# A change to a kernel

A Trainium2 kernel in raw Bass for eight cores. Each change is traced through the code before it is run; then its result is given, and at the end why.

## The inputs

From the reference program:

~~~python
kernel_name = 'mk_seq_postln_d1_jaxref_r8_e93d8a'
~~~

The reference program's inputs, by name, type and shape, before any split over the cores:

~~~text
L0_attn_x: float32 [2, 2048, 128]
L0_attn_W_in: float32 [128, 512]
L0_attn_conv_w: float32 [256, 1, 4]
L0_attn_conv_b: float32 [256]
L0_attn_W_x: float32 [256, 33]
L0_attn_A_log: float32 [256, 16]
L0_attn_D_param: float32 [256]
L0_attn_dt_bias: float32 [256]
L0_attn_W_out: float32 [256, 128]
L0_ffn_w_gate: float32 [352, 128]
L0_ffn_w_up: float32 [352, 128]
L0_ffn_w_down: float32 [128, 352]
~~~

## The kernel

This version passes the check below. Parts that the changes do not touch are left out, as marked.

~~~python
from contextlib import ExitStack
import concourse.bass as bass
from concourse import mybir
F32 = mybir.dt.float32
BF16 = mybir.dt.bfloat16
ALU = mybir.AluOpType
ACT = mybir.ActivationFunctionType
AX_X = mybir.AxisListType.X
P = 128
DM = 128
NH = 2
DI = NH * P
NS = 16
NTAP = 4
HALO = NTAP - 1
FI = 352
FJ = -(-FI // P)
FP = FJ * P
QB = 16
WCOLS = 2 * FP + FI
EPS = 1e-5
LOGIT_MAX = 40.0
MAGIC = float(2 ** 22)
LEAST = 1.5 * MAGIC
SHRINK = 1.0 - 2.0 ** -22
N_CORES = 8
T = 512
N_PRE_T = 3 * T
LEN = (T, 2 * T, T)
N_PRE = len(LEN) - 1
SEG = N_PRE
OFF = tuple(sum(LEN[:c]) for c in range(N_PRE + 1))
PIECES = tuple(n // T for n in LEN)
ALL_T = sum(LEN)
TT = T // P
GROUPS = tuple((t, t + 1) for t in range(TT))
Q_FIRST = tuple(lo * FI // QB for lo, _ in GROUPS)
VEC_STATES = ((12, 14), (0, 3, 6, 9, 12))
AT_CONV = (0, 13)
AT_Z = (1, 1)
AT_R = (4, 2)
AT_LESS = (8, 5)
AT_LESS2 = (10, 7)
AT_SILU = (5, 2)
AT_DT = (9, 5)
AT_MID = (10, 7)
AT_THIRD = (11, 9)
AT_CLAMP = (6, 3)
AT_SOFTPLUS = (10, 6)
AT_LAG = 11
AT_U = (11, 10)
AT_ZERO = 11
AT_TURN = 13
AT_KEEP = 1
FFN_ORDER = (0, 1, 2, 0, 0, 3, 1, 1, 2, 2, 0, 0, 3, 0, 0, 3, 1, 1, 0, 1, 0, 1, 0, 2, 3, 2, 1, 2,
             1, 2, 1, 3, 3, 2, 3, 2, 2, 0, 3, 0, 3, 0, 3, 0, 1, 0, 1, 1, 1, 2, 1, 2, 0, 2, 3, 0,
             3, 0, 3, 2, 1, 2, 1, 3, 1, 3, 2, 2, 3, 2, 3, 3, 0, 1, 0, 1, 2, 2, 3, 3, 3)
N_WEIGHT = 8
N_WIDE = N_WEIGHT // 2
N_BROW = 4
N_BWIDE = 2
N_CROW = 3
N_PROD = 3
N_H = 3
V_PROD = ((NS - 2, 1), (NS - 1, 0), (NS - 1, 1))
N_SPLIT = 3
ROWS = N_SPLIT * 2 * NS
LOOK = 2
LAG = 2
C_LATE = 1
WARM_UP = 9
WARM_HEAD = 20
WARM_X = (16, 0, 0, 0)
WARM_H = (4, 2, 2, 0)
QSTEPS = 8
Q_ABS = 5
PACK = {}
# ... lines 78 to 80 left out
PACK_COLS = sum(w for _, w in PACK.values())
def is_vec(c, s):
    return s in VEC_STATES[c]
def drives(c, s, half=NH - 1):
    done = sum(t < s + (half == NH - 1) for t in VEC_STATES[c]) * PIECES[c]
    return sum(len(VEC_STATES[b]) * PIECES[b] for b in range(c)) + done + (half < NH - 1)
def weighed(c, s, half=NH - 1):
    done = sum(t not in VEC_STATES[c] for t in range(s + (half == NH - 1))) * PIECES[c]
    return sum((NS - len(VEC_STATES[b])) * PIECES[b] for b in range(c)) + done + (half < NH - 1)
def sums(c, s, half=NH - 1):
    return NH * (c * NS + s) + half + 1
def last_vec(c, s):
    return max(((b, t) for b in range(N_PRE) for t in VEC_STATES[b] if (b, t) < (c, s)), default=None)
def mamba_ffn_program(nc, x_pre, x_seg, x_rows, pack, taps, w_in_d, w_out_d, w_ffn, out):
    ctx = ExitStack()
    with ctx:
        def sb(name, shape, dt=F32):
            return ctx.enter_context(nc.sbuf_tensor(name, shape, dt))
        def bank(name):
            return ctx.enter_context(nc.psum_tensor(name, [P, T], F32))
        def sem(name):
            return ctx.enter_context(nc.semaphore(name))
        packed = sb("packed", [P, PACK_COLS])
        def param(name, *shape):
            at, width = PACK[name]
            t = packed[:, at:at + width]
            return t.rearrange("p (h n) -> p h n", h=NH) if shape else t
        conv_bias, dt_b, d_skip, valid, ident, pick = (param(n) for n in ("conv_b", "dt_bias", "D", "valid", "eye", "pick"))
        a_log, w_x = param("A_log", NH), param("W_x", NH)
        w_in = sb("w_in", [P, 2 * DI])
        taps_bc = sb("taps_bc", [P, DI, NTAP])
        w_conv = sb("w_conv", [P, NTAP, DI])
        w_valid = sb("w_valid", [P, N_PRE_T // T, NH, 2 * NS])
# ... lines 114 to 123 left out
        seg_t = sb("seg_t", [P, HALO + T])
        xc = sb("xc", [P, NH, ALL_T])
        silu_z = sb("silu_z", [P, NH, T])
        pick_row = sb("pick_row", [ROWS, 2 * NS], BF16)
        neg_eye = sb("neg_eye", [(N_SPLIT - 1) * 2 * NS, 2 * NS], BF16)
        bc_rest = sb("bc_rest", [4 * NS, T])
        bc_parts = sb("bc_parts", [ROWS, ALL_T], BF16)
# ... lines 131 to 134 left out
        acc = sb("acc", [P, N_PRE, NH, NS])
# ... lines 136 to 156 left out
        def tokens(c, piece=None):
            if piece is None:
                return slice(OFF[c], OFF[c] + LEN[c])
            return slice(OFF[c] + piece * T, OFF[c] + (piece + 1) * T)
        def h_at(s, halves):
            return lag[:, halves, s % N_H * T:(s % N_H + 1) * T]
        def prod_at(s, halves):
            return dt[:, halves, s % N_PROD * T:(s % N_PROD + 1) * T]
        def c_row_at(s):
            return xc[:, 0, s % N_CROW * T:(s % N_CROW + 1) * T]
        def weight_at(c, s, half):
            if PIECES[c] == 2:
                return weight[:, s % N_WIDE * 2 + half]
            return weight[:, s % N_WEIGHT, half * T:(half + 1) * T]
        kd_banks = ctx.enter_context(nc.psum_tensor("kd_banks", [P, 4, T], F32))
        row_banks = ctx.enter_context(nc.psum_tensor("row_banks", [P, 4, T], F32))
        def wide(banks, first):
            return banks[:, first:first + 2].rearrange("p b t -> p (b t)")
        d_banks = kd_banks[:, 2:4]
        d_bank = [kd_banks[:, 2 + half] for half in range(NH)]
        b_bank = [row_banks[:, i] for i in range(N_BROW)]
        k_bank = [kd_banks[:, i] for i in range(2)]
        conv_bank = [k_bank, [wide(kd_banks, 0), wide(kd_banks, 2)], k_bank]
        r_bank = [k_bank[0], wide(kd_banks, 0), k_bank[0]]
        bc_bank = [k_bank[1], wide(kd_banks, 2), k_bank[1]]
        zero_bank = [b_bank[3], wide(kd_banks, 0)]
        def piece_of(bank, piece):
            return bank[:, piece * T:(piece + 1) * T]
        def row_bank(c, s):
            return wide(row_banks, s % N_BWIDE * 2) if PIECES[c] == 2 else b_bank[s % N_BROW]
        seg_b_bank, seg_c_bank = b_bank[0:2], b_bank[2:4]
        y_bank = k_bank
        tile_first, tile_second = (*d_bank, *b_bank[2:4]), (*b_bank[0:2], *k_bank)
        first_banks, second_banks = ([banks[lo:hi] for lo, hi in GROUPS] for banks in (tile_first, tile_second))
        def tile_at(banks, g, first=0):
            n = GROUPS[g][1] - GROUPS[g][0]
            return banks[:, first * n * P:(first + 1) * n * P]
# ... lines 194 to 216 left out
        xc_ready = sem("xc_ready")
        z_done = sem("z_done")
        z_ready = sem("z_ready")
        r_done = sem("r_done")
        bc_done = sem("bc_done")
        pick_ready = sem("pick_ready")
        neg_ready = sem("neg_ready")
        w_valid_ready = sem("w_valid_ready")
        bc_part = sem("bc_part")
        bc_high = sem("bc_high")
        bc_mid = sem("bc_mid")
        bc_ready = sem("bc_ready")
# ... lines 229 to 232 left out
        lag_ready = sem("lag_ready")
        u_ready = sem("u_ready")
        b_rep = sem("b_rep")
        drive_done = sem("drive_done")
        w_ready = sem("w_ready")
        z_weighted = sem("z_weighted")
        acc_done = sem("acc_done")
# ... lines 240 to 271 left out
        def _(sp):
            first = T + HALO
            for half in range(NH):
                at = slice(half * P, (half + 1) * P)
                sp.dma_start(w_in[:, at], w_in_d[:, at]).then_inc(conv_loaded[half], 16)
                sp.dma_start(taps_bc[:, at, :], taps[:, at, :].broadcast_to([P, P, NTAP])).then_inc(conv_loaded[half], 16)
                if half == 0:
                    sp.dma_start(pre_t[:, 0:first], x_pre[:, 0:first]).then_inc(first_loaded, 16)
                    sp.dma_start(packed[:, :], pack).then_inc(loaded, 16)
            sp.dma_start(w_raw[:, :], w_ffn).then_inc(ffn_loaded, 16)
            sp.dma_start(w_out[:, :, :], w_out_d).then_inc(ffn_loaded, 16)
            sp.dma_start(pre_t[:, first:], x_pre[:, first:]).then_inc(x_loaded, 16)
            sp.dma_start(seg_t[:, :], x_seg).then_inc(x_loaded, 16)
            sp.dma_start(w_in[:, DI:], w_in_d[:, DI:]).then_inc(x_loaded, 16)
            sp.dma_start(x_res[:, :, :], x_rows.rearrange("(t p) d -> p t d", p=P)).then_inc(res_loaded, 16)
            for (lo, hi), last_norm in zip(GROUPS, normed[1]):
                sp.wait_ge(last_norm, hi - lo)
                sp.dma_start(out[lo * P:hi * P, :].rearrange("(t p) d -> p t d", p=P),
                             out_rows[:, lo:hi]).then_inc(stored, 16)
            sp.wait_ge(stored, 16 * len(GROUPS))
        @block.tensor
        def _(pe):
            mm, turn = nc.tensor.matmul, nc.tensor.transpose
            def conv(c, half, piece, taps_from):
                if piece == 0 and taps_from == 0:
                    if c == 0:
                        pe.wait_ge(wc_ready, half + 1)
                    if c == 1 and half == 0:
                        pe.wait_ge(dt_ready, NH)
                        pe.wait_ge(bc_ready, 1)
                    if c == 1 and half == 1:
                        pe.wait_ge(x_loaded, 48)
                        pe.wait_ge(wc_ready, NH)
                    if c == SEG:
                        pe.wait_ge(lag_ready, N_PRE * NH)
                for tap in range(taps_from, taps_from + 2):
                    if c == SEG:
                        moving = seg_t[:, tap:tap + T]
                    else:
                        first = OFF[c] + piece * T + HALO - tap
                        moving = pre_t[:, first:first + T]
                    last = mm(piece_of(conv_bank[c][half], piece), w_conv[:, tap, half * P:(half + 1) * P], moving,
                              start=tap == 0, stop=tap == NTAP - 1)
                if taps_from + 2 == NTAP and piece + 1 == PIECES[c]:
                    last.then_inc(conv_done[half], 1)
            def z(half):
                pe.wait_ge(xc_ready, SEG * NH + half + 1)
                mm(k_bank[half][:, :], w_in[:, DI + half * P:DI + (half + 1) * P], seg_t[:, HALO:HALO + T],
                   start=True, stop=True).then_inc(z_done, 1)
            def r(c):
                if c == 0:
                    pe.wait_ge(loaded, 16)
                pe.wait_ge(xc_ready, (c + 1) * NH)
                if c == SEG:
                    pe.wait_ge(z_ready, 1)
                for piece in range(PIECES[c]):
                    for half in range(NH):
                        last = mm(piece_of(r_bank[c], piece), w_x[:, half, 2 * NS:2 * NS + 1].broadcast_to([P, P]),
                                  xc[:, half, tokens(c, piece)], start=half == 0, stop=half == NH - 1)
                last.then_inc(r_done, 1)
            def bc(c, parts):
                if c == SEG:
                    pe.wait_ge(z_ready, 2)
                if c == 0:
                    pe.wait_ge(w_valid_ready, 1)
                if c == 1 and parts == 1:
                    pe.wait_ge(neg_ready, 1)
                if parts > 0:
                    pe.wait_ge(bc_part, (c - 1) * (N_SPLIT - 1) + parts + 1)
                taken = slice((parts - 1) * 2 * NS, parts * 2 * NS)
                for piece in range(PIECES[c]):
                    to = piece_of(bc_bank[c], piece)[0:2 * NS]
                    if parts == 0:
                        for half in range(NH):
                            by = w_x[:, half, 0:2 * NS] if c == SEG else w_valid[:, OFF[c] // T + piece, half]
                            last = mm(to, by, xc[:, half, tokens(c, piece)], start=half == 0, stop=half == NH - 1)
                    else:
                        last = mm(to, neg_eye[taken, :], bc_parts[taken, tokens(c, piece)], start=False, stop=True,
                                  skip_group_check=True)
                last.then_inc(bc_done, 1)
            def row_read(c, s):
                if is_vec(c, s):
                    pe.wait_ge(drive_done, drives(c, s))
                else:
                    pe.wait_ge(acc_done, sums(c, s))
            def stay_warm(bank, products):
                last = None
                for _ in range(products):
                    last = mm(bank, zeros[:, 0:P], zeros[:, 0:bank.shape[-1]], start=True, stop=True)
                return last
            def zero_r():
                pe.wait_ge(dt_ready, 2 * NH)
                for piece in range(PIECES[1]):
                    last = stay_warm(piece_of(zero_bank[1], piece), 1)
                last.then_inc(d_zeroed, 1)
            def row(c, s):
                if s == 0:
                    pe.wait_ge(bc_ready, c + 1)
                if (c, s) == (0, 0):
                    pe.wait_ge(pick_ready, 1)
                if (c, s) == (0, 3):
                    pe.wait_ge(lag_ready, NH)
                if c == 0 and s >= N_BROW:
                    row_read(0, s - N_BROW)
                if c == 1 and s < N_BWIDE:
                    row_read(0, NS - N_BROW + 2 * s)
                    row_read(0, NS - N_BROW + 2 * s + 1)
                if c == 1 and s >= N_BWIDE:
                    row_read(1, s - N_BWIDE)
                for piece in range(PIECES[c]):
                    last = mm(piece_of(row_bank(c, s), piece), pick_row[:, s:s + 1].broadcast_to([ROWS, P]),
                              bc_parts[:, tokens(c, piece)], start=True, stop=True)
                last.then_inc(b_rep, 1)
            def turn_weights(n):
                pe.wait_ge(wq, QSTEPS)
                if n == 0:
                    pe.wait_ge(dt_ready, (SEG + 1) * NH)
                if n == 1:
                    pe.wait_ge(bc_ready, SEG + 1)
                if n == 2:
                    pe.wait_ge(w_kept, 1)
                for j in range(FJ):
                    last = turn(k_bank[n % 2][:, j * P:(j + 1) * P],
                                w_quant[:, (n * FJ + j) * P:(n * FJ + j + 1) * P], ident)
                last.then_inc(w_turned, 1)
            pe.wait_ge(zeros_ready, 1)
            stay_warm(zero_bank[0], WARM_UP).then_inc(d_zeroed, 1)
            pe.wait_ge(first_loaded, 16)
            for half in range(NH):
                conv(0, half, 0, 0)
                conv(0, half, 0, 2)
            r(0)
            bc(0, 0)
            conv(1, 1, 0, 0)
            conv(1, 1, 0, 2)
            conv(1, 1, 1, 0)
            conv(1, 1, 1, 2)
            for first in range(N_BROW):
                row(0, first)
            for s in range(NS):
                if s + N_BROW < NS:
                    row(0, s + N_BROW)
                if s == AT_CONV[0]: conv(1, 0, 0, 0)
                if s == AT_CONV[0] + 1: conv(1, 0, 0, 2)
                if s == AT_CONV[0] + 2: conv(1, 0, 1, 0)
                if s == AT_CONV[0] + 3: conv(1, 0, 1, 2)
                if s == AT_R[0]:
                    r(1)
                    bc(1, 0)
                if s == AT_LESS[0]: bc(1, 1)
                if s == AT_LESS2[0]: bc(1, 2)
                if s == AT_ZERO: zero_r()
                if s == AT_CONV[1]: conv(SEG, 0, 0, 0)
                if s == AT_CONV[1] + 1: conv(SEG, 0, 0, 2)
                if s == AT_CONV[1] + 2: conv(SEG, 1, 0, 0)
                if s == NS - N_BROW + 1: row(1, 0)
                if s == NS - N_BROW + 3: row(1, 1)
            for s in range(NS):
                if s + N_BWIDE < NS:
                    row(1, s + N_BWIDE)
                if s == 0: conv(SEG, 1, 0, 2)
                if (1, s) == AT_Z:
                    z(0)
                    z(1)
                if s == AT_R[1]:
                    r(SEG)
                    bc(SEG, 0)
                if s == AT_LESS[1]: bc(SEG, 1)
                if s == AT_LESS2[1]: bc(SEG, 2)
                if s == AT_TURN:
                    for part in range(3):
                        turn_weights(part)
            def seg_rows(s):
                for banks, first, at, read, reads, done in ((seg_b_bank, 0, s, sdrive_ready, NH, sb_rep),
                                                            (seg_c_bank, 2, NS + s, c_ready, 1, sc_rep)):
                    if s < 2:
                        row_read(N_PRE - 1, NS - N_BWIDE + first // 2)
                    else:
                        pe.wait_ge(read, (s - 1) * reads)
                    mm(banks[s % 2][:, :], pick_row[:, at:at + 1].broadcast_to([ROWS, P]), bc_parts[:, tokens(SEG)],
                       start=True, stop=True).then_inc(done, 1)
            def skip():
                pe.wait_ge(w_kept, 3)
                pe.wait_ge(skip_ready, 1)
                for half in range(NH):
                    mm(y_bank[half][:, :], skip_diag[:, half], xc[:, half, tokens(SEG)], start=True, stop=False)
# ... lines 458 to 492 left out
            def add_x1(g):
                pe.wait_ge(hid_ready[g], 1)
                mm(down_at[g], ident, x1[:, g], start=True, stop=False)
            def turn_qh(g):
                pe.wait_ge(qh[g], QSTEPS)
                for j in range(FJ):
                    last = turn(turn_h_at[g][:, j * P:(j + 1) * P], hid_q[:, g, j * P:(j + 1) * P], ident)
                last.then_inc(qh_turned[g], 1)
            def down(g):
                pe.wait_ge(qht[g], 1)
                for j in range(FJ):
                    last = mm(down_at[g], hid_qt[:, j, g * P:(g + 1) * P], down_t[:, j], start=False, stop=j == FJ - 1)
                last.then_inc(down_done[g], 1)
# ... lines 506 to 548 left out
        def _(act):
            fn = nc.scalar.activation
            def exp_tables():
                nc.scalar.preload_act_table_set("natural_log_exp_and_others")
            exp_tables()
            act.wait_ge(loaded, 16)
            fn(a_neg[:, :, :], a_log, ACT.Exp).then_inc(a_done, 1)
            act.wait_ge(a_done, 1)
            nc.scalar.mul(a_neg[:, :, :], a_neg[:, :, :], -1.0).then_inc(a_done, 1)
            def silu_x(c, half):
                act.wait_ge(conv_done[half], c + 1)
                fn(xc[:, half, tokens(c)], conv_bank[c][half], ACT.Silu, bias=conv_bias[:, half:half + 1]).then_inc(xc_ready, 1)
            def silu_of_z(half):
                act.wait_ge(z_done, half + 1)
                fn(silu_z[:, half], k_bank[half][:, :], ACT.Silu).then_inc(z_ready, 1)
            def take_bc(c, part):
                act.wait_ge(bc_done, (c - 1) * N_SPLIT + part + 2)
                nc.scalar.copy(bc_parts[part * 2 * NS:(part + 1) * 2 * NS, tokens(c)],
                               bc_bank[c][0:2 * NS]).then_inc(bc_part if part < N_SPLIT - 1 else bc_ready, 1)
            def log_exp(c):
                e = [dt[:, half, tokens(c)] for half in range(NH)]
                for half in range(NH):
                    act.wait_ge(v_ready, c * NH + half + 1)
                    fn(e[half], e[half], ACT.Exp).then_inc(sp_exp, 1)
                for half in range(NH):
                    act.wait_ge(sp_exp, c * NH + half + 1)
                    fn(e[half], e[half], ACT.Ln, bias=1.0).then_inc(sp_ln, 1)
            def weights(c, s):
                if c == 0 and s >= N_WEIGHT:
# ... lines 578 to 587 left out
            def keep_weights(n):
                act.wait_ge(w_turned, n + 1)
                to = (gate_t[:, :], up_t[:, :], down_t[:, :, :].rearrange("p j d -> p (j d)"))[n]
                nc.scalar.copy(to, k_bank[n % 2][:, 0:FP]).then_inc(w_kept, 1)
# ... lines 592 to 627 left out
            def take_c(s):
                act.wait_ge(sc_rep, s + 1)
                if s >= N_CROW:
                    act.wait_ge(prod_ready, s - N_CROW + 1)
                nc.scalar.copy(c_row_at(s), seg_c_bank[s % 2][:, :]).then_inc(c_ready, 1)
# ... lines 633 to 638 left out
            def magnitude(q, n, to):
                act.wait_ge(q, Q_ABS - 1)
                fn(to, n, ACT.Abs, scale=MAGIC).then_inc(q, 1)
            def abs_x(g):
                at = slice(Q_FIRST[g] * QB, Q_FIRST[g] * QB + DM)
                magnitude(qx[g], q_n[:, at], q_m[:, at])
            def abs_h(g):
                at = slice(Q_FIRST[g] * QB, Q_FIRST[g] * QB + FI)
                magnitude(qh[g], q_n[:, at], q_m[:, at])
            def keep_qx(g):
                act.wait_ge(qx_turned[g], 1)
                nc.scalar.copy(x1_qt[:, g * P:(g + 1) * P], turn_x_at[g]).then_inc(qxt[g], 1)
            def silu_gate(g):
                act.wait_ge(gate_done[g], 1)
                fn(gate[:, g], gate_at[g][0], ACT.Silu).then_inc(gate_ready[g], 1)
            def keep_qh(g):
                act.wait_ge(qh_turned[g], 1)
                nc.scalar.copy(hid_qt[:, :, g * P:(g + 1) * P],
                               turn_h_at[g].rearrange("p (j t) -> p j t", t=P)).then_inc(qht[g], 1)
# ... lines 658 to 694 left out
        def quantise(engine, ops, step, q, src, tiles, width, dst, first=0):
            blocks = tiles * width // QB
            n_, m_ = (t[:, first * QB:(first + blocks) * QB] for t in (q_n, q_m))
            scale, inv = (t[:, first:first + blocks] for t in (q_scale, q_inv))
            def spread(t):
                return t.unsqueeze(2).broadcast_to([P, blocks, QB])
            def by_block(t):
                return t.rearrange("p (b k) -> p b k", k=QB)
            if step > 1:
                engine.wait_ge(q, step - 1)
            if step == 1:
                ops.tensor_reduce(scale, by_block(src), AX_X, ALU.max, apply_absolute_value=True).then_inc(q, 1)
            if step == 2:
                ops.tensor_scalar(scale, scale, 1.0 / 6.0, 1e-12, ALU.mult, ALU.max).then_inc(q, 1)
            if step == 3:
                ops.reciprocal(inv, scale).then_inc(q, 1)
            if step == 4:
                ops.scalar_tensor_tensor(by_block(n_), by_block(src), SHRINK, spread(inv), ALU.mult,
                                         ALU.mult).then_inc(q, 1)
            if step == 6:
                ops.scalar_tensor_tensor(n_, m_, LEAST, n_, ALU.max, ALU.subtract).then_inc(q, 1)
            if step == 7:
                ops.scalar_tensor_tensor(n_, m_, LEAST, n_, ALU.max, ALU.subtract).then_inc(q, 1)
            if step == 8:
                ops.tensor_tensor(dst, n_.rearrange("p (t b k) -> p t b k", t=tiles, k=QB),
                                spread(scale).rearrange("p (t b) k -> p t b k", t=tiles), ALU.mult).then_inc(q, 1)
# ... lines 721 to 728 left out
        def _(vec):
            V = nc.vector
            def quantise_weights(step):
                if step == 1:
                    vec.wait_ge(ffn_loaded, 16 * n_ffn_loads)
                quantise(vec, V, step, wq, w_raw, 1, WCOLS, w_quant[:, 0:WCOLS].rearrange("p (t b k) -> p t b k", t=1, k=QB))
# ... lines 735 to 738 left out
                quantise(vec, V, step, qx[g], x1[:, lo:hi].rearrange("p t d -> p (t d)"), hi - lo, DM,
                         x1_q[:, lo:hi].rearrange("p t (b k) -> p t b k", k=QB), Q_FIRST[g])
            def clamp(c):
                vec.wait_ge(r_done, c + 1)
                for half in range(NH):
                    V.tensor_scalar(dt[:, half, tokens(c)], r_bank[c], dt_b[:, half:half + 1], LOGIT_MAX,
                                    ALU.add, ALU.min).then_inc(v_ready, 1)
            def softplus(c):
                for half in range(NH):
                    vec.wait_ge(sp_ln, c * NH + half + 1)
                    V.scalar_tensor_tensor(dt[:, half, tokens(c)], r_bank[c], dt_b[:, half:half + 1],
                                           dt[:, half, tokens(c)], ALU.add, ALU.max).then_inc(dt_ready, 1)
            def run_lag(c):
                if c == 0:
                    vec.wait_ge(lag0_ready, 1)
                vec.wait_ge(d_zeroed, c + 1)
                for half in range(NH):
                    vec.wait_ge(dt_ready, c * NH + half + 1)
                    if c > 0:
                        vec.wait_ge(lag_ready, (c - 1) * NH + half + 1)
                    V.tensor_tensor_scan(lag[:, half, 1 + OFF[c]:1 + OFF[c] + LEN[c]], zero_bank[c],
                                         dt[:, half, tokens(c)], lag[:, half, OFF[c]:OFF[c] + 1],
                                         ALU.max, ALU.add).then_inc(lag_ready, 1)
            def drive_step(c, s, half):
                if half == 0:
                    vec.wait_ge(b_rep, c * NS + s + 1)
                    vec.wait_ge(u_ready, c + 1)
                    if last_vec(c, s) is None:
                        vec.wait_ge(bc_ready, 2)
                    else:
                        vec.wait_ge(acc_done, sums(*last_vec(c, s)))
                if PIECES[c] == 1:
                    row = row_bank(c, s).unsqueeze(1).broadcast_to([P, NH, T])
                    V.tensor_tensor(d_banks, u[:, :, tokens(c)], row, ALU.mult).then_inc(drive_done, 1)
                else:
                    if half == 1:
                        vec.wait_ge(acc_done, sums(c, s, 0))
                    V.tensor_tensor(wide(kd_banks, 2), u[:, half, tokens(c)], row_bank(c, s),
                                    ALU.mult).then_inc(drive_done, 1)
            def sum_step(c, s):
                for half in range(NH):
                    if is_vec(c, s):
                        if half == 1 and PIECES[c] == 2:
                            drive_step(c, s, 1)
                        vec.wait_ge(w_ready, sums(c, s, half))
                        vec.wait_ge(drive_done, drives(c, s, half if PIECES[c] == 2 else NH - 1))
                        by = wide(kd_banks, 2) if PIECES[c] == 2 else d_bank[half]
                    else:
                        vec.wait_ge(b_rep, c * NS + s + 1)
                        vec.wait_ge(z_weighted, weighed(c, s, half if PIECES[c] == 2 else NH - 1))
                        by = row_bank(c, s)
                    w = weight_at(c, s, half)
                    V.scalar_tensor_tensor(w, w, 1.0, by, ALU.mult, ALU.mult,
                                           accum_out=acc[:, c, half, s:s + 1]).then_inc(acc_done, 1)
            def first_state():
                vec.wait_ge(acc_done, NH * NS * N_PRE)
                V.tensor_tensor(h0[:, :, :], acc[:, 0], acc[:, 1], ALU.add).then_inc(h0_step, 1)
            def seg_drive_step(s, half):
                if s == 0 and half == 0:
                    vec.wait_ge(u_ready, SEG + 1)
                    vec.wait_ge(acc_done, sums(*last_vec(SEG, 0)))
                vec.wait_ge(sb_rep, s + 1)
                if s > 0:
                    vec.wait_ge(h_ready, NH * (s - 1) + half + 1)
                V.tensor_tensor(d_bank[half], u[:, half, tokens(SEG)], seg_b_bank[s % 2],
                                ALU.mult).then_inc(sdrive_ready, 1)
            def scan_step(s, half):
                if s == 0 and half == 0:
# ... lines 807 to 813 left out
            def weigh_h(s, half):
                vec.wait_ge(c_ready, s + 1)
                vec.wait_ge(h_ready, NH * s + half + 1)
                vec.wait_ge(summed, NH * (s - N_PROD + 1))
                V.tensor_tensor(prod_at(s, half), h_at(s, half), c_row_at(s), ALU.mult).then_inc(v_prod_ready, 1)
# ... lines 819 to 825 left out
            def norm_stats(g, which):
                vec.wait_ge((out_done, down_done)[which][g], 1)
                V.bn_stats(stats[:, which, g], (out_at, down_at)[which][g]).then_inc(bn[which][g], 1)
            def norm_aggregate(g, which):
                vec.wait_ge(bn[which][g], 1)
                for t in range(*GROUPS[g]):
                    last = V.bn_aggr(mean_var[:, which, t], stats[:, which, t])
                last.then_inc(mv[which][g], 1)
            def norm_apply_last(g):
                vec.wait_ge(rstd_ready[1][g], 1)
                V.tensor_scalar(out_rows[:, g], down_at[g], mean_var[:, 1, g, 0:1], rstd[:, 1, g:g + 1],
                                ALU.subtract, ALU.mult).then_inc(normed[1][g], 1)
            def hidden(g, t):
                vec.wait_ge(up_done[t], 1)
                vec.wait_ge(gate_ready[t], 1)
                V.tensor_tensor(hid[:, t], gate[:, t], up_at[g][t - GROUPS[g][0]], ALU.mult).then_inc(hid_ready[t], 1)
# ... lines 842 to 874 left out
            rest = bc_rest[2 * NS:4 * NS, 0:LEN[0]]
            vec.wait_ge(bc_done, 1)
            V.tensor_copy(high, k_bank[1][0:2 * NS, 0:LEN[0]]).then_inc(bc_part, 1)
            vec.wait_ge(bc_part, 1)
            V.tensor_tensor(rest, k_bank[1][0:2 * NS, 0:LEN[0]], high, ALU.subtract).then_inc(bc_high, 1)
            softplus(0)
            run_lag(0)
            vec.wait_ge(bc_mid, 1)
            V.tensor_tensor(low, rest, mid, ALU.subtract).then_inc(bc_ready, 1)
            for c in range(N_PRE):
                for s in range(NS):
                    ahead = divmod(c * NS + s + 1, NS)
                    if ahead[0] < N_PRE and is_vec(*ahead):
                        drive_step(*ahead, 0)
                    sum_step(c, s)
                    n = c + 1
                    if s == AT_CLAMP[c]: clamp(n)
                    if s == AT_SOFTPLUS[c]: softplus(n)
                    if n < SEG and s == AT_LAG: run_lag(n)
            for half in range(NH):
                seg_drive_step(0, half)
            first_state()
# ... lines 897 to 909 left out
        def _(pool):
            G = nc.gpsimd
            G.memset(zeros[:, :], 0.0).then_inc(zeros_ready, 1)
            G.memset(minus_half[:, :], -0.5).then_inc(fills, 1)
            G.memset(eps[:, :], EPS).then_inc(fills, 1)
            G.memset(w_quant[:, WCOLS:], 0.0).then_inc(fills, 1)
            G.memset(hid_q[:, :, FI:], 0.0).then_inc(fills, 1)
            def dt_times_x(c):
                pool.wait_ge(dt_ready, (c + 1) * NH)
                pool.wait_ge(xc_ready, (c + 1) * NH)
                to, step, x = (t[:, :, tokens(c)] for t in (u, dt, xc))
                G.tensor_tensor(to, step, x, ALU.mult).then_inc(u_ready, 1)
            def weigh_u(c, s):
                pool.wait_ge(u_ready, c + 1)
                if PIECES[c] == 1:
                    pool.wait_ge(w_ready, sums(c, s))
                    w = weight[:, s % N_WEIGHT].rearrange("p (h t) -> p h t", h=NH)
                    G.tensor_tensor(w, w, u[:, :, tokens(c)], ALU.mult).then_inc(z_weighted, 1)
                    return
                for half in range(NH):
                    pool.wait_ge(w_ready, sums(c, s, half))
                    w = weight_at(c, s, half)
                    G.tensor_tensor(w, w, u[:, half, tokens(c)], ALU.mult).then_inc(z_weighted, 1)
            def weigh_h(s):
                pool.wait_ge(c_ready, s + 1)
                pool.wait_ge(h_ready, NH * (s + 1))
                if s >= N_PROD:
                    pool.wait_ge(summed, NH * (s - N_PROD + 1))
                halves = [half for half in range(NH) if (s, half) not in V_PROD]
                if halves:
                    at = slice(halves[0], halves[-1] + 1)
                    row = c_row_at(s).unsqueeze(1).broadcast_to([P, len(halves), T])
                    G.tensor_tensor(prod_at(s, at), h_at(s, at), row, ALU.mult).then_inc(prod_ready, 1)
            def inverse_deviation(g, which):
                lo, hi = GROUPS[g]
                pool.wait_ge(mv[which][g], 1)
                to = rstd[:, which, lo:hi]
                G.tensor_tensor(to, mean_var[:, which, lo:hi, 1], eps[:, lo:hi], ALU.add).then_inc(var[which][g], 1)
                pool.wait_ge(var[which][g], 1)
                G.tensor_tensor(to, to, minus_half[:, lo:hi], ALU.pow).then_inc(rstd_ready[which][g], 1)
                if (g, which) != (len(GROUPS) - 1, 1):
                    pool.wait_ge(rstd_ready[which][g], 1)
                    G.tensor_scalar(shift[:, which, lo:hi], mean_var[:, which, lo:hi, 0], rstd[:, which, lo:hi], -1.0,
                                    ALU.mult, ALU.mult).then_inc(shift_ready[which][g], 1)
            pool.wait_ge(fills, 4)
            dt_times_x(0)
            for c in range(N_PRE):
                for s in range(NS):
                    if not is_vec(c, s):
                        weigh_u(c, s)
                    if s == AT_U[c]: dt_times_x(c + 1)
            for s in range(NS):
                weigh_h(s)
            for g in range(len(GROUPS)):
                inverse_deviation(g, 0)
            for g in range(len(GROUPS)):
                inverse_deviation(g, 1)
def kernel(**inputs):
# ... lines 968 to 975 left out
    def by_channel(a):
        return a.reshape(NH, P, -1).transpose(1, 0, 2).reshape(P, -1)
# ... lines 978 to 990 left out
    pick[0:N_SPLIT * 2 * NS] = np.tile(np.eye(2 * NS, dtype=np.float32), (N_SPLIT, 1))
    in_maps = []
    for core in range(N_CORES):
# ... lines 994 to 1002 left out
        parts = {"conv_b": by_channel(arrays["attn_conv_b"]), "dt_bias": by_channel(arrays["attn_dt_bias"]),
                 "D": by_channel(arrays["attn_D_param"]), "valid": valid, "A_log": by_channel(arrays["attn_A_log"]),
                 "W_x": by_channel(arrays["attn_W_x"]), "eye": np.eye(P, dtype=np.float32), "pick": pick}
# ... lines 1006 to 1009 left out
    args = [nc.dram_tensor("in_" + n, in_maps[0][n].shape, F32, kind="ExternalInput").ap() for n in order]
    out = nc.dram_tensor("out", (T, DM), F32, kind="ExternalOutput").ap()
# ... lines 1012 to 1016 left out
~~~

## The check

Each version is built for the chip and then run in the instruction-level simulator with its race detector on. The run must end, and the outputs must be finite and agree with the reference within bounds. A version can fail by a data race, a semaphore race, a deadlock, NaN or inf, wrong values, a read of memory that it has not written, or a refusal by the build. The simulator fills memory that was never written with NaN and refuses most reads of bytes that still belong to an earlier tile. The race detector takes semaphore waits and drains, with what follows from them, as order. Queue order serves between TensorE's matmuls and transposes, except in the row-tile case below; on another engine it does not order a compute instruction's write after an earlier compute instruction's read, whatever the distance. It also counts as data races, when nothing orders them, two engines on one PSUM bank and 32-partition quadrant, reads included; two matmuls from different row tiles of one tiling mode into one bank and quadrant; and two Pool instructions in which different Q7 cores both read or both write the same 16 partitions, the cores being counted from each operand's start partition. A wait on an engine's compute instruction covers its earlier compute instructions. Most reads of SBUF or PSUM bytes last written under another tensor's name are refused, padding included.

## Change 1, to the kernel above

~~~diff
--- before.py
+++ after.py
@@ -35,30 +35,31 @@
 TT = T // P
 GROUPS = tuple((t, t + 1) for t in range(TT))
 Q_FIRST = tuple(lo * FI // QB for lo, _ in GROUPS)
-VEC_STATES = ((12, 14), (0, 3, 6, 9, 12))
-AT_CONV = (0, 13)
-AT_Z = (1, 1)
-AT_R = (4, 2)
-AT_LESS = (8, 5)
-AT_LESS2 = (10, 7)
-AT_SILU = (5, 2)
-AT_DT = (9, 5)
-AT_MID = (10, 7)
-AT_THIRD = (11, 9)
-AT_CLAMP = (6, 3)
-AT_SOFTPLUS = (10, 6)
-AT_LAG = 11
-AT_U = (11, 10)
-AT_ZERO = 11
-AT_TURN = 13
+VEC_STATES = ((0, 4, 8, 12), (1, 4, 8, 11, 14))
+AT_TAPS = 0
+AT_SEG_TAPS = 0
+AT_Z = 4
+AT_R = (4, 6)
+AT_BC = (6, 7)
+AT_LESS = (9, 9)
+AT_LESS2 = (11, 11)
+AT_SILU = (8, 7)
+AT_DT = (11, 10)
+AT_MID = (12, 12)
+AT_THIRD = (13, 13)
+AT_CLAMP = (6, 7)
+AT_SOFTPLUS = (8, 9)
+AT_LAG = 9
+AT_U = (10, 11)
+AT_ZERO = 8
+AT_TURN = 14
 AT_KEEP = 1
 FFN_ORDER = (0, 1, 2, 0, 0, 3, 1, 1, 2, 2, 0, 0, 3, 0, 0, 3, 1, 1, 0, 1, 0, 1, 0, 2, 3, 2, 1, 2,
              1, 2, 1, 3, 3, 2, 3, 2, 2, 0, 3, 0, 3, 0, 3, 0, 1, 0, 1, 1, 1, 2, 1, 2, 0, 2, 3, 0,
              3, 0, 3, 2, 1, 2, 1, 3, 1, 3, 2, 2, 3, 2, 3, 3, 0, 1, 0, 1, 2, 2, 3, 3, 3)
 N_WEIGHT = 8
 N_WIDE = N_WEIGHT // 2
-N_BROW = 4
-N_BWIDE = 2
+N_BROW = 2
 N_CROW = 3
 N_PROD = 3
 N_H = 3
@@ -174,19 +175,21 @@
             return banks[:, first:first + 2].rearrange("p b t -> p (b t)")
         d_banks = kd_banks[:, 2:4]
         d_bank = [kd_banks[:, 2 + half] for half in range(NH)]
-        b_bank = [row_banks[:, i] for i in range(N_BROW)]
+        b_bank = [row_banks[:, i] for i in range(4)]
         k_bank = [kd_banks[:, i] for i in range(2)]
         conv_bank = [k_bank, [wide(kd_banks, 0), wide(kd_banks, 2)], k_bank]
         r_bank = [k_bank[0], wide(kd_banks, 0), k_bank[0]]
         bc_bank = [k_bank[1], wide(kd_banks, 2), k_bank[1]]
         zero_bank = [b_bank[3], wide(kd_banks, 0)]
+        drive_banks = [row_banks[:, 2:4], kd_banks[:, 2:4]]
+        drive_wide = wide(kd_banks, 2)
         def piece_of(bank, piece):
             return bank[:, piece * T:(piece + 1) * T]
         def row_bank(c, s):
-            return wide(row_banks, s % N_BWIDE * 2) if PIECES[c] == 2 else b_bank[s % N_BROW]
-        seg_b_bank, seg_c_bank = b_bank[0:2], b_bank[2:4]
+            return wide(row_banks, (s + 1) % N_BROW * 2) if PIECES[c] == 2 else b_bank[s % N_BROW]
+        seg_b_bank, seg_c_bank = b_bank[2:4], b_bank[0:2]
         y_bank = k_bank
-        tile_first, tile_second = (*d_bank, *b_bank[2:4]), (*b_bank[0:2], *k_bank)
+        tile_first, tile_second = (*d_bank, *seg_c_bank), (*seg_b_bank, *k_bank)
         first_banks, second_banks = ([banks[lo:hi] for lo, hi in GROUPS] for banks in (tile_first, tile_second))
         def tile_at(banks, g, first=0):
             n = GROUPS[g][1] - GROUPS[g][0]
@@ -219,6 +222,7 @@
         z_ready = sem("z_ready")
         r_done = sem("r_done")
         bc_done = sem("bc_done")
+        rest_done = sem("rest_done")
         pick_ready = sem("pick_ready")
         neg_ready = sem("neg_ready")
         w_valid_ready = sem("w_valid_ready")
@@ -292,8 +296,8 @@
         @block.tensor
         def _(pe):
             mm, turn = nc.tensor.matmul, nc.tensor.transpose
-            def conv(c, half, piece, taps_from):
-                if piece == 0 and taps_from == 0:
+            def conv(c, half, piece, taps):
+                if piece == 0 and taps[0] == 0:
                     if c == 0:
                         pe.wait_ge(wc_ready, half + 1)
                     if c == 1 and half == 0:
@@ -304,7 +308,7 @@
                         pe.wait_ge(wc_ready, NH)
                     if c == SEG:
                         pe.wait_ge(lag_ready, N_PRE * NH)
-                for tap in range(taps_from, taps_from + 2):
+                for tap in taps:
                     if c == SEG:
                         moving = seg_t[:, tap:tap + T]
                     else:
@@ -312,43 +316,37 @@
                         moving = pre_t[:, first:first + T]
                     last = mm(piece_of(conv_bank[c][half], piece), w_conv[:, tap, half * P:(half + 1) * P], moving,
                               start=tap == 0, stop=tap == NTAP - 1)
-                if taps_from + 2 == NTAP and piece + 1 == PIECES[c]:
+                if taps[-1] + 1 == NTAP and piece + 1 == PIECES[c]:
                     last.then_inc(conv_done[half], 1)
             def z(half):
-                pe.wait_ge(xc_ready, SEG * NH + half + 1)
-                mm(k_bank[half][:, :], w_in[:, DI + half * P:DI + (half + 1) * P], seg_t[:, HALO:HALO + T],
+                pe.wait_ge(acc_done, sums(*last_vec(1, AT_Z + 1)))
+                mm(d_bank[half], w_in[:, DI + half * P:DI + (half + 1) * P], seg_t[:, HALO:HALO + T],
                    start=True, stop=True).then_inc(z_done, 1)
-            def r(c):
+            def r(c, piece):
                 if c == 0:
                     pe.wait_ge(loaded, 16)
                 pe.wait_ge(xc_ready, (c + 1) * NH)
-                if c == SEG:
-                    pe.wait_ge(z_ready, 1)
-                for piece in range(PIECES[c]):
-                    for half in range(NH):
-                        last = mm(piece_of(r_bank[c], piece), w_x[:, half, 2 * NS:2 * NS + 1].broadcast_to([P, P]),
-                                  xc[:, half, tokens(c, piece)], start=half == 0, stop=half == NH - 1)
+                for half in range(NH):
+                    last = mm(piece_of(r_bank[c], piece), w_x[:, half, 2 * NS:2 * NS + 1].broadcast_to([P, P]),
+                              xc[:, half, tokens(c, piece)], start=half == 0, stop=half == NH - 1)
                 last.then_inc(r_done, 1)
-            def bc(c, parts):
-                if c == SEG:
-                    pe.wait_ge(z_ready, 2)
+            def bc(c, piece):
                 if c == 0:
                     pe.wait_ge(w_valid_ready, 1)
-                if c == 1 and parts == 1:
+                for half in range(NH):
+                    by = w_x[:, half, 0:2 * NS] if c == SEG else w_valid[:, OFF[c] // T + piece, half]
+                    last = mm(piece_of(bc_bank[c], piece)[0:2 * NS], by, xc[:, half, tokens(c, piece)],
+                              start=half == 0, stop=half == NH - 1)
+                last.then_inc(bc_done, 1)
+            def less(c, part):
+                if c == 1 and part == 1:
                     pe.wait_ge(neg_ready, 1)
-                if parts > 0:
-                    pe.wait_ge(bc_part, (c - 1) * (N_SPLIT - 1) + parts + 1)
-                taken = slice((parts - 1) * 2 * NS, parts * 2 * NS)
+                pe.wait_ge(bc_part, (c - 1) * (N_SPLIT - 1) + part + 1)
+                taken = slice((part - 1) * 2 * NS, part * 2 * NS)
                 for piece in range(PIECES[c]):
-                    to = piece_of(bc_bank[c], piece)[0:2 * NS]
-                    if parts == 0:
-                        for half in range(NH):
-                            by = w_x[:, half, 0:2 * NS] if c == SEG else w_valid[:, OFF[c] // T + piece, half]
-                            last = mm(to, by, xc[:, half, tokens(c, piece)], start=half == 0, stop=half == NH - 1)
-                    else:
-                        last = mm(to, neg_eye[taken, :], bc_parts[taken, tokens(c, piece)], start=False, stop=True,
-                                  skip_group_check=True)
-                last.then_inc(bc_done, 1)
+                    last = mm(piece_of(bc_bank[c], piece)[0:2 * NS], neg_eye[taken, :], bc_parts[taken, tokens(c, piece)],
+                              start=False, stop=True, skip_group_check=True)
+                last.then_inc(rest_done, 1)
             def row_read(c, s):
                 if is_vec(c, s):
                     pe.wait_ge(drive_done, drives(c, s))
@@ -369,15 +367,13 @@
                     pe.wait_ge(bc_ready, c + 1)
                 if (c, s) == (0, 0):
                     pe.wait_ge(pick_ready, 1)
-                if (c, s) == (0, 3):
-                    pe.wait_ge(lag_ready, NH)
-                if c == 0 and s >= N_BROW:
-                    row_read(0, s - N_BROW)
-                if c == 1 and s < N_BWIDE:
-                    row_read(0, NS - N_BROW + 2 * s)
-                    row_read(0, NS - N_BROW + 2 * s + 1)
-                if c == 1 and s >= N_BWIDE:
-                    row_read(1, s - N_BWIDE)
+                if s >= N_BROW:
+                    row_read(c, s - N_BROW)
+                if (c, s) == (1, 0):
+                    pe.wait_ge(acc_done, sums(*last_vec(1, 0)))
+                if (c, s) == (1, 1):
+                    row_read(0, NS - 2)
+                    row_read(0, NS - 1)
                 for piece in range(PIECES[c]):
                     last = mm(piece_of(row_bank(c, s), piece), pick_row[:, s:s + 1].broadcast_to([ROWS, P]),
                               bc_parts[:, tokens(c, piece)], start=True, stop=True)
@@ -398,46 +394,43 @@
             stay_warm(zero_bank[0], WARM_UP).then_inc(d_zeroed, 1)
             pe.wait_ge(first_loaded, 16)
             for half in range(NH):
-                conv(0, half, 0, 0)
-                conv(0, half, 0, 2)
-            r(0)
+                conv(0, half, 0, range(NTAP))
+            r(0, 0)
             bc(0, 0)
-            conv(1, 1, 0, 0)
-            conv(1, 1, 0, 2)
-            conv(1, 1, 1, 0)
-            conv(1, 1, 1, 2)
-            for first in range(N_BROW):
-                row(0, first)
+            conv(1, 1, 0, range(NTAP))
+            conv(1, 1, 1, range(NTAP))
+            for s in range(N_BROW):
+                row(0, s)
             for s in range(NS):
                 if s + N_BROW < NS:
                     row(0, s + N_BROW)
-                if s == AT_CONV[0]: conv(1, 0, 0, 0)
-                if s == AT_CONV[0] + 1: conv(1, 0, 0, 2)
-                if s == AT_CONV[0] + 2: conv(1, 0, 1, 0)
-                if s == AT_CONV[0] + 3: conv(1, 0, 1, 2)
-                if s == AT_R[0]:
-                    r(1)
-                    bc(1, 0)
-                if s == AT_LESS[0]: bc(1, 1)
-                if s == AT_LESS2[0]: bc(1, 2)
+                if s == AT_TAPS: conv(1, 0, 0, range(0, 2))
+                if s == AT_TAPS + 1: conv(1, 0, 0, range(2, 4))
+                if s == AT_TAPS + 2: conv(1, 0, 1, range(0, 2))
+                if s == AT_TAPS + 3: conv(1, 0, 1, range(2, 4))
+                if s == AT_R[0]: r(1, 0)
+                if s == AT_R[0] + 1: r(1, 1)
+                if s == AT_BC[0]: bc(1, 0)
+                if s == AT_BC[0] + 1: bc(1, 1)
+                if s == AT_LESS[0]: less(1, 1)
+                if s == AT_LESS2[0]: less(1, 2)
                 if s == AT_ZERO: zero_r()
-                if s == AT_CONV[1]: conv(SEG, 0, 0, 0)
-                if s == AT_CONV[1] + 1: conv(SEG, 0, 0, 2)
-                if s == AT_CONV[1] + 2: conv(SEG, 1, 0, 0)
-                if s == NS - N_BROW + 1: row(1, 0)
-                if s == NS - N_BROW + 3: row(1, 1)
+                if s == NS - 2: row(1, 0)
+            row(1, 1)
             for s in range(NS):
-                if s + N_BWIDE < NS:
-                    row(1, s + N_BWIDE)
-                if s == 0: conv(SEG, 1, 0, 2)
-                if (1, s) == AT_Z:
+                if s + N_BROW < NS:
+                    row(1, s + N_BROW)
+                if s == AT_SEG_TAPS: conv(SEG, 0, 0, range(0, 2))
+                if s == AT_SEG_TAPS + 1: conv(SEG, 0, 0, range(2, 4))
+                if s == AT_SEG_TAPS + 2: conv(SEG, 1, 0, range(0, 2))
+                if s == AT_SEG_TAPS + 3: conv(SEG, 1, 0, range(2, 4))
+                if s == AT_Z:
                     z(0)
                     z(1)
-                if s == AT_R[1]:
-                    r(SEG)
-                    bc(SEG, 0)
-                if s == AT_LESS[1]: bc(SEG, 1)
-                if s == AT_LESS2[1]: bc(SEG, 2)
+                if s == AT_R[1]: r(SEG, 0)
+                if s == AT_BC[1]: bc(SEG, 0)
+                if s == AT_LESS[1]: less(SEG, 1)
+                if s == AT_LESS2[1]: less(SEG, 2)
                 if s == AT_TURN:
                     for part in range(3):
                         turn_weights(part)
@@ -445,7 +438,7 @@
                 for banks, first, at, read, reads, done in ((seg_b_bank, 0, s, sdrive_ready, NH, sb_rep),
                                                             (seg_c_bank, 2, NS + s, c_ready, 1, sc_rep)):
                     if s < 2:
-                        row_read(N_PRE - 1, NS - N_BWIDE + first // 2)
+                        row_read(N_PRE - 1, NS - N_BROW + first // 2)
                     else:
                         pe.wait_ge(read, (s - 1) * reads)
                     mm(banks[s % 2][:, :], pick_row[:, at:at + 1].broadcast_to([ROWS, P]), bc_parts[:, tokens(SEG)],
@@ -560,9 +553,12 @@
                 fn(xc[:, half, tokens(c)], conv_bank[c][half], ACT.Silu, bias=conv_bias[:, half:half + 1]).then_inc(xc_ready, 1)
             def silu_of_z(half):
                 act.wait_ge(z_done, half + 1)
-                fn(silu_z[:, half], k_bank[half][:, :], ACT.Silu).then_inc(z_ready, 1)
+                fn(silu_z[:, half], d_bank[half], ACT.Silu).then_inc(z_ready, 1)
             def take_bc(c, part):
-                act.wait_ge(bc_done, (c - 1) * N_SPLIT + part + 2)
+                if part == 0:
+                    act.wait_ge(bc_done, sum(PIECES[0:c + 1]))
+                else:
+                    act.wait_ge(rest_done, (c - 1) * (N_SPLIT - 1) + part)
                 nc.scalar.copy(bc_parts[part * 2 * NS:(part + 1) * 2 * NS, tokens(c)],
                                bc_bank[c][0:2 * NS]).then_inc(bc_part if part < N_SPLIT - 1 else bc_ready, 1)
             def log_exp(c):
@@ -739,7 +735,7 @@
                 quantise(vec, V, step, qx[g], x1[:, lo:hi].rearrange("p t d -> p (t d)"), hi - lo, DM,
                          x1_q[:, lo:hi].rearrange("p t (b k) -> p t b k", k=QB), Q_FIRST[g])
             def clamp(c):
-                vec.wait_ge(r_done, c + 1)
+                vec.wait_ge(r_done, sum(PIECES[0:c + 1]))
                 for half in range(NH):
                     V.tensor_scalar(dt[:, half, tokens(c)], r_bank[c], dt_b[:, half:half + 1], LOGIT_MAX,
                                     ALU.add, ALU.min).then_inc(v_ready, 1)
@@ -763,33 +759,34 @@
                 if half == 0:
                     vec.wait_ge(b_rep, c * NS + s + 1)
                     vec.wait_ge(u_ready, c + 1)
-                    if last_vec(c, s) is None:
+                    if (c, s) == (0, VEC_STATES[0][0]):
+                        vec.wait_ge(lag_ready, NH)
+                    elif (c, s) == (1, VEC_STATES[1][0]):
                         vec.wait_ge(bc_ready, 2)
                     else:
                         vec.wait_ge(acc_done, sums(*last_vec(c, s)))
+                    if (c, last_vec(c, s)) == (1, last_vec(1, AT_Z + 1)):
+                        vec.wait_ge(z_ready, NH)
                 if PIECES[c] == 1:
                     row = row_bank(c, s).unsqueeze(1).broadcast_to([P, NH, T])
-                    V.tensor_tensor(d_banks, u[:, :, tokens(c)], row, ALU.mult).then_inc(drive_done, 1)
+                    V.tensor_tensor(drive_banks[c], u[:, :, tokens(c)], row, ALU.mult).then_inc(drive_done, 1)
                 else:
                     if half == 1:
                         vec.wait_ge(acc_done, sums(c, s, 0))
-                    V.tensor_tensor(wide(kd_banks, 2), u[:, half, tokens(c)], row_bank(c, s),
+                    V.tensor_tensor(drive_wide, u[:, half, tokens(c)], row_bank(c, s),
                                     ALU.mult).then_inc(drive_done, 1)
-            def sum_step(c, s):
-                for half in range(NH):
-                    if is_vec(c, s):
-                        if half == 1 and PIECES[c] == 2:
-                            drive_step(c, s, 1)
-                        vec.wait_ge(w_ready, sums(c, s, half))
-                        vec.wait_ge(drive_done, drives(c, s, half if PIECES[c] == 2 else NH - 1))
-                        by = wide(kd_banks, 2) if PIECES[c] == 2 else d_bank[half]
-                    else:
-                        vec.wait_ge(b_rep, c * NS + s + 1)
-                        vec.wait_ge(z_weighted, weighed(c, s, half if PIECES[c] == 2 else NH - 1))
-                        by = row_bank(c, s)
-                    w = weight_at(c, s, half)
-                    V.scalar_tensor_tensor(w, w, 1.0, by, ALU.mult, ALU.mult,
-                                           accum_out=acc[:, c, half, s:s + 1]).then_inc(acc_done, 1)
+            def sum_half(c, s, half):
+                if is_vec(c, s):
+                    vec.wait_ge(w_ready, sums(c, s, half))
+                    vec.wait_ge(drive_done, drives(c, s, half if PIECES[c] == 2 else NH - 1))
+                    by = drive_wide if PIECES[c] == 2 else drive_banks[c][:, half]
+                else:
+                    vec.wait_ge(b_rep, c * NS + s + 1)
+                    vec.wait_ge(z_weighted, weighed(c, s, half if PIECES[c] == 2 else NH - 1))
+                    by = row_bank(c, s)
+                w = weight_at(c, s, half)
+                V.scalar_tensor_tensor(w, w, 1.0, by, ALU.mult, ALU.mult,
+                                       accum_out=acc[:, c, half, s:s + 1]).then_inc(acc_done, 1)
             def first_state():
                 vec.wait_ge(acc_done, NH * NS * N_PRE)
                 V.tensor_tensor(h0[:, :, :], acc[:, 0], acc[:, 1], ALU.add).then_inc(h0_step, 1)
@@ -881,16 +878,24 @@
             run_lag(0)
             vec.wait_ge(bc_mid, 1)
             V.tensor_tensor(low, rest, mid, ALU.subtract).then_inc(bc_ready, 1)
-            for c in range(N_PRE):
-                for s in range(NS):
-                    ahead = divmod(c * NS + s + 1, NS)
-                    if ahead[0] < N_PRE and is_vec(*ahead):
-                        drive_step(*ahead, 0)
-                    sum_step(c, s)
-                    n = c + 1
-                    if s == AT_CLAMP[c]: clamp(n)
-                    if s == AT_SOFTPLUS[c]: softplus(n)
-                    if n < SEG and s == AT_LAG: run_lag(n)
+            drive_step(0, 0, 0)
+            for s in range(NS):
+                if s + 1 < NS and is_vec(0, s + 1):
+                    drive_step(0, s + 1, 0)
+                sum_half(0, s, 0)
+                sum_half(0, s, 1)
+                if s == AT_CLAMP[0]: clamp(1)
+                if s == AT_SOFTPLUS[0]: softplus(1)
+                if s == AT_LAG: run_lag(1)
+            for s in range(NS):
+                sum_half(1, s, 0)
+                if is_vec(1, s):
+                    drive_step(1, s, 1)
+                elif s + 1 < NS and is_vec(1, s + 1):
+                    drive_step(1, s + 1, 0)
+                sum_half(1, s, 1)
+                if s == AT_CLAMP[1]: clamp(SEG)
+                if s == AT_SOFTPLUS[1]: softplus(SEG)
             for half in range(NH):
                 seg_drive_step(0, half)
             first_state()
~~~

### Trace

1. The hunks in diff order.
 - Constants: `VEC_STATES` becomes `((0,4,8,12),(1,4,8,11,14))`. The AT_* places move, and `N_BROW` is 2 for both chunks.
 - Banks: chunk 0 rows use row banks R0,R1, chunk 0 drives use R2,R3, and chunk 1 rows alternate R2R3/R0R1. `seg_b_bank` and `seg_c_bank` swap, and `tile_first`/`tile_second` follow. Semaphore `rest_done` is new.
 - PE: `conv` takes a tap range, `z` writes D2,D3 (kd banks 2,3), `r` and `bc` go per piece, `less` is split off, and the `row` waits and PE order are rewritten.
 - ACT: `silu_of_z` reads D banks, and `take_bc` waits on `bc_done`/`rest_done`.
 - DVE: the `clamp` count, the `drive_step` waits, `sum_half`, and two separate loops.

2. Do chunk 0 rows overwrite unread banks? `row_bank(0,s)` is R0 for even s and R1 for odd s. Row (0,2) runs `row_read(0,0)`, a vec state, so it waits `drive_done>=drives(0,0)`=1. Row (0,3) waits acc_done 4, the sums of state 1. Row (0,15) waits `sums(0,13)`=28. Each wait names the last DVE reader of that bank.

3. Does the drive of (0,0) collide on R3, which is also `zero_bank[0]`? PE's warm-up write to R3 precedes `d_zeroed` 1, which `run_lag(0)` waits for. The drive waits `lag_ready` NH=2, so both scans reading R3 have completed. Row (0,3) now lands in R1, so losing its lag wait costs nothing. Drive (0,4) waits `acc_done>=sums(0,0)`=2, covering both halves.

4. The handover to chunk 1. Row (1,0) goes to `(0+1)%2*2`=2, R2R3. Its last readers are the sums of (0,12), and `sums(*last_vec(1,0))`=26 covers both. Row (1,1) goes to R0R1 and waits 30 and 32. Neither 14 nor 15 is vec in chunk 0, so acc_done is the right counter. The b_rep order is 0..15 at PE s up to 13, then (1,0) as 17 and (1,1) as 18, as `c*NS+s+1` asks.

5. Does chunk 1's half interleaving break the drive counts? Chunk 0 gives 4. `drive_step(1,1,0)` makes 5, and `drives(1,1,0)`=4+0+1=5. Half 1 makes 6, matching. State 4 gives 7,8; state 8 gives 9,10; state 14 ends at 14. The early drive of s+1 sits between the halves of s, and no two vec states are adjacent, so the counts stay in order. Half 1 waits `sums(c,s,0)`, so D2D3 is not overwritten before half 0's sum has read it.

6. D2D3 hold conv(1,1), then bc(1), then drives, z and drives again. bc(1,0) is behind r's `xc_ready` 4, so the conv has been read. Drive (1,1) waits `bc_ready` 2, ACT's last read. z waits `sums(1,4)`=42, after the sums of state 4. Does drive (1,8) wait for z? `last_vec(1,8)`=(1,4)=`last_vec(1,5)`, so it waits `z_ready` 2, ACT's reads of both banks. Drive (1,4) has `last_vec`=(1,1) and does not wait on z, which avoids a cycle. w_in and seg_t are behind the earlier x_loaded 48.

7. K banks. conv(1,0) keeps its dt_ready 2 and bc_ready 1 waits. r(1,*) follows xc_ready 4. `zero_r` at s=8 waits dt_ready 4, after softplus reads K0K1. conv(SEG) waits `lag_ready` 4, the scans of K0K1. r(SEG) in K0 and bc(SEG) in K1 follow xc_ready 6, the silus of both conv halves. Dropping z_ready is right, since z left the K banks. turn_weights still waits dt_ready 6 and bc_ready 3.

8. Counters. r_done increments are 1,2,1; `clamp` waits 3 and 4. bc_done is 1,2,1; `take_bc` waits 3 and 4. rest_done waits are 1,2 and 3,4. `less` waits bc_part 2,3 and 4,5, where DVE gave the first and ACT the others. Could less lose its base? It uses start=False on the same bank, partitions 0..31, and nothing writes D2D3 in chunk 1's case, or K1 in SEG's, between bc and less. By the Trainium skill's PSUM page the bits stay set, so it adds.

9. Deadlock in chunk 0? r(1,0) at PE s=4 needs silu_x(1,0). That needs conv(1,0), which ends at PE s=3 behind row (0,5) and sums (0,3). clamp after DVE s=6 needs r(1,1) at PE s=5, behind row (0,7) and sums (0,5). softplus at DVE s=8 needs log_exp. `zero_r` at PE s=8 comes after row (0,10), which needs only drive (0,8); rows 8, 9 and 10 are all out before it waits on softplus. run_lag at DVE s=9 then finds d_zeroed 2. less at PE s=9 and 11 need sums 9 and 11, and row (1,0) at PE s=14 waits for bc_ready 2 with row (0,15) already issued. No cycle shows.

10. ACT's main loop and the `weights` body are left out. The visible limit is eight narrow or four wide weight slots. If AT_DT=11 sits with weights (0,11), that needs sums (0,3), and clamp at 6 does not need it. For chunk 1, place 10 needs sums (1,6) while clamp is at 7. AT_SILU=7 needs convs and z from PE s up to 4, so drive (1,8) at DVE s=7 gets z_ready, and row (1,8) is issued at PE s=6 before r(SEG). The unchanged ACT order had z's silu before log_exp, because the former r(SEG) waited on it. The exact places remain unseen.

11. Pool: dt_times_x(1) after s=10 needs dt_ready 4 from DVE s=8. dt_times_x(SEG) after s=11 needs 6 from DVE s=9; Pool has supplied states 9 and 10 by then. `weighed` counts non-vec states from the same table.

12. Segment start. The R2R3 row (1,14) is vec, so seg_b waits drive_done 14, its last read. The R0R1 row (1,15) is not, so seg_c waits acc_done 64. Seg drives wait `sums(1,14)`=62 for the D banks. The tile lists keep seg_c in first and seg_b in second, the same roles as before. The left-out tail waits are not shown.

13. Operand legality: the drive reads u from SBUF and one PSUM row, with two-bank output as before. `drive_banks[c][:, half]` is one bank, the only PSUM input of the sum. No SBUF growth.

14. No fault is found in the printed lines. The riskiest new access is z in D2D3 between vector drives, closed by `vec.wait_ge(z_ready, NH)` and the wait on 42. The remaining risk is a cycle through ACT's unseen placement. The forecast is a pass.

Verdict before the run: it passes the check (chance of passing: 83 in 100).

### Result

The version passed the check.

## Why change 1 passed

A near version failed with a data race:

~~~text
RaceCondition: Single-core race (core 0)
READ(bc_parts) without proper synchronization with prior op WRITE(bc_parts) which is Activation instruction #48, but this READ is only synchronized with Activation instructions through #47.
Prior Instruction I-595 : ACT TensorCopy wait:S[rest_done]>=2 out=[dt.bfloat16@bc_parts_set+131584:[[2048, 32], [1, 1024]]] in=[dt.float32@kd_banks_set+1024:[[2048, 32], [1, 1024]]]  update:S[bc_ready]++1
[cut]
~~~

From that version to this one:

~~~diff
--- before.py
+++ after.py
@@ -187,8 +187,8 @@
             return bank[:, piece * T:(piece + 1) * T]
         def row_bank(c, s):
-            return wide(row_banks, s % N_BROW * 2) if PIECES[c] == 2 else b_bank[s % N_BROW]
-        seg_b_bank, seg_c_bank = b_bank[0:2], b_bank[2:4]
+            return wide(row_banks, (s + 1) % N_BROW * 2) if PIECES[c] == 2 else b_bank[s % N_BROW]
+        seg_b_bank, seg_c_bank = b_bank[2:4], b_bank[0:2]
         y_bank = k_bank
-        tile_first, tile_second = (*d_bank, *b_bank[2:4]), (*b_bank[0:2], *k_bank)
+        tile_first, tile_second = (*d_bank, *seg_c_bank), (*seg_b_bank, *k_bank)
         first_banks, second_banks = ([banks[lo:hi] for lo, hi in GROUPS] for banks in (tile_first, tile_second))
         def tile_at(banks, g, first=0):
@@ -371,8 +371,8 @@
                     row_read(c, s - N_BROW)
                 if (c, s) == (1, 0):
+                    pe.wait_ge(acc_done, sums(*last_vec(1, 0)))
+                if (c, s) == (1, 1):
                     row_read(0, NS - 2)
                     row_read(0, NS - 1)
-                if (c, s) == (1, 1):
-                    pe.wait_ge(acc_done, sums(*last_vec(1, 0)))
                 for piece in range(PIECES[c]):
                     last = mm(piece_of(row_bank(c, s), piece), pick_row[:, s:s + 1].broadcast_to([ROWS, P]),
@@ -416,6 +416,6 @@
                 if s == AT_LESS2[0]: less(1, 2)
                 if s == AT_ZERO: zero_r()
-                if s == NS - 2: row(1, 1)
-            row(1, 0)
+                if s == NS - 2: row(1, 0)
+            row(1, 1)
             for s in range(NS):
                 if s + N_BROW < NS:
~~~

The easiest place to break is the handover to chunk 1's rows. For the chunk 1 row issued at `s == NS - 2`, whose own other wait is `acc_done` 26, it is `if s == 0: pe.wait_ge(bc_ready, c + 1)` that orders the read of `bc_parts` after ACT's last copy, so with the wait placed there state 0 has to be the row issued first. Here `if s == NS - 2: row(1, 0)` comes before `row(1, 1)`. The first call takes `bc_ready` 2, and PE's later instructions inherit it.

The near version issued `row(1, 1)` there and `row(1, 0)` afterwards. Its `row(1, 1)` waited only for `acc_done` 26, which says nothing about the third split. The message names I-595, with `rest_done>=2` and an update of `bc_ready`: `take_bc(1, 2)`. The reader is not printed; likely it is that `row(1, 1)`. The deciding rule, from the message, is that the read was ordered only through Activation #47, while the write is #48.

The swap also puts `b_rep` in state order: 17 is row 0, 18 is row 1. In the near order 17 would have admitted the sum of state 0 on row 1's increment (not run as a separate fault). With the order swapped, `(s + 1) % N_BROW` gives row 0 banks 2 and 3, freed at `acc_done` 26, and row 1 banks 0 and 1, freed at 30 and 32.

On a chip. No chip run of this version is shown, and a pass in the simulator leaves that open.

The trace in hindsight. The forecast was right. Step 4 came nearest to the deciding place: bank handover, counts 26, 30 and 32, and `b_rep` 17 and 18 all recount correctly. It did not ask who orders `bc_parts` for `row(1, 1)`. Step 9 mentions "row (1,0) at PE s=14 waits for bc_ready 2", but only to exclude a cycle, so the data dependence was left unclosed. Steps 10 and 12 touch left-out lines: the ACT placement, including the guess about why z's silu came before `log_exp`, and the tail's waits. The pass settles both doubts for the simulator: no cycle and no reported race.

To carry over. When a wait sits under a first-index test such as `s == 0` and the calls are reordered or moved across a chunk boundary, check that this index is still issued first on that engine, and that counted increments still arrive in the order the readers assume.
